# A change to a kernel

A Trainium2 kernel in raw Bass. Each change is traced through the code before it is run; then its result is given, and at the end why.

## The inputs

From the reference program:

~~~python
kernel_name = 'mk_adj_preln_d2_adj_r2_76f7c5'
~~~

The reference program's inputs, by name, type and shape:

~~~text
x: float32 [1354, 256]
adj: int32 [1354, 1354]
L0_gnn_a: float32 [512, 1]
L1_gnn_in_W: float32 [256, 256]
L1_gnn_in_b: float32 [256]
L1_gnn_out_W: float32 [256, 256]
L1_gnn_out_b: float32 [256]
L1_gnn_r_W: float32 [256, 768]
L1_gnn_r_b: float32 [256]
L1_gnn_z_W: float32 [256, 768]
L1_gnn_z_b: float32 [256]
L1_gnn_h_W: float32 [256, 768]
L1_gnn_h_b: float32 [256]
L1_gnn_o1_W: float32 [256, 256]
L1_gnn_o1_b: float32 [256]
L1_gnn_o2_W: float32 [256, 256]
L1_gnn_o2_b: float32 [256]
~~~

## The kernel

This version passes the check below. Parts that the changes do not touch are left out, as marked.

~~~python
from contextlib import ExitStack
import concourse.bass as bass
from concourse import mybir
ALU = mybir.AluOpType
ACT = mybir.ActivationFunctionType
F32 = mybir.dt.float32
F32R = mybir.dt.float32r
I32 = mybir.dt.int32
P = 128
BANK = 512
STEPS = 5
EPS = 1e-5
NEG_BIG = 9000000000000000.0
SLOTS = 11264
Z, R, H = 0, 1, 2
def gat_ggnn_kernel(nc, x, adj, a, in_W, in_b, out_W, out_b, r_W, r_b, z_W, z_b, h_W, h_b,
                    o1_W, o1_b, o2_W, o2_b, out):
    N, DIM = x.shape
    assert DIM == 2 * P and N % 2 == 0
    NT = -(-N // P)
    LAST = N - (NT - 1) * P
    rows = [P] * (NT - 1) + [LAST]
    FT = NT - 1
    G3 = 3 * DIM
    TPC = BANK // P
    starts = list(range(0, N, BANK))
    chunks = [(c0, min(BANK, N - c0)) for c0 in starts]
    NC = len(chunks)
    LC = NC - 1
# ... lines 30 to 33 left out
    x1_dram = nc.dram_tensor("x1_scratch", (N, DIM), F32).ap()
    ctx = ExitStack()
    with ctx:
        base = -(-nc.sbuf_base // 32) * 32
        def place(name, shape, dtype, offset):
            words = 1
            for n in shape[1:]:
                words *= n
            offset += offset % 8
            assert base + offset + 4 * words <= nc.sbuf_usable_end, (name, offset)
            return nc.alloc_sbuf_tensor_at(name, shape, dtype, offset=base + offset, align_bytes=8), \
                offset + 4 * words
        A_rows, at = place("A_rows", [P, NT, N], F32R, 0)
        cols_at = at
        A_cols, at = place("A_cols", [P, NT, N], F32R, at)
        ident, at = place("ident", [P, P], F32, at)
        beta, at = place("beta", [P, 2, 6], F32, at)
        gate_b, at = place("gate_b", [P, 6], F32, at)
        arena = at
        W_hi, at = place("W_hi", [P, 6, G3], F32R, arena)
        W_lo, at = place("W_lo", [P, 6, G3], F32R, at)
        nodes_at = at
        S_hi, lo_at = place("S_hi", [P, NT, DIM], F32R, nodes_at)
        S_lo, at = place("S_lo", [P, NT, DIM], F32R, lo_at)
        ST, at = place("ST", [P, 2, N], F32, at)
        uv_at = at
        UV_hi, at = place("UV_hi", [P, 4, BANK], F32R, at)
        UV_lo, at = place("UV_lo", [P, 4, BANK], F32R, at)
        SC_hi, at = place("SC_hi", [P, 2, BANK], F32R, at)
        SC_lo, at = place("SC_lo", [P, 2, BANK], F32R, at)
        tmp, at = place("tmp", [P, BANK], F32, at)
        degree_at = at
        DEG, at = place("DEG", [P, 2, N], F32, at)
        A_int, at = place("A_int", [P, 2, N], I32, arena)
        scores, at = place("scores", [P, 2, N], F32, at)
        leaky, at = place("leaky", [P, 1, N], F32, at)
        b_row, at = place("b_row", [P, N], F32, at)
        A_sum, at = place("A_sum", [P, N], F32, nodes_at + 2 * NT * DIM * 4)
        PT, at = place("PT", [P, 2, NT, P], F32, nodes_at)
        h, at = place("h", [P, NT, DIM], F32, lo_at)
        product, at = place("product", [P, NT, DIM], F32, nodes_at)
        W_f32, at = place("W_f32", [P, 6, G3], F32, uv_at)
        X, at = place("X", [P, NT, DIM], F32, at)
        assert at <= degree_at + 4 * N
        at = nodes_at + 2 * NT * DIM * 4 + 4 * N
        stats, at = place("stats", [P, NT, 6], F32, at)
        mean_var, at = place("mean_var", [P, NT, 2], F32, at)
        std, at = place("std", [P, NT], F32, at)
        rstd, at = place("rstd", [P, NT], F32, at)
        newton, at = place("newton", [P, NT], F32, at)
        a_col, at = place("a_col", [P, NT], F32, at)
        b_col, at = place("b_col", [P, NT], F32, at)
        row_max, at = place("row_max", [P, NT], F32, at)
        neg_max, at = place("neg_max", [P, NT], F32, at)
        row_sum, at = place("row_sum", [P, NT], F32, at)
        inv_sum, at = place("inv_sum", [P, NT], F32, at)
        ones, at = place("ones", [P, P], F32R, at)
        assert at <= uv_at
        gate_nat, at = place("gate_nat", [P, 3, 2, G3], F32, cols_at)
        gate_T, at = place("gate_T", [P, 4, G3], F32, at)
        msg_nat, at = place("msg_nat", [P, 2, 2, DIM], F32, at)
        msg_bias, at = place("msg_bias", [P, 2, 2], F32, at)
        a_bc, at = place("a_bc", [P, 2, DIM], F32, at)
        assert at <= 2 * cols_at
        o_nat, at = place("o_nat", [P, 2, 2, DIM], F32, 0)
        o_T, at = place("o_T", [P, 2, 2, DIM], F32, at)
        o1_bias, at = place("o1_bias", [P, 2], F32, at)
        o2_bias, at = place("o2_bias", [P, DIM], F32, at)
        x1_back, at = place("x1_back", [P, NT, DIM], F32, at)
        result, at = place("result", [P, NT, DIM], F32, at)
        assert at <= cols_at
        YT, at = place("YT", [P, 2, N], F32, cols_at)
        def f32(ap):
            return ap.bitcast(F32)
        uvp = ctx.enter_context(nc.psum_tensor("uvp", [P, 4, BANK], F32))
        gp = ctx.enter_context(nc.psum_tensor("gp", [P, 4, BANK], F32))
        def sem(name):
            return ctx.enter_context(nc.semaphore(name))
        a_in, msg_in, bias_in = sem("a_in"), sem("msg_in"), sem("bias_in")
        x_in = [sem(f"x_in{q}") for q in range(NC)]
        gate_in = [sem(f"gate_in{g}") for g in range(3)]
        adj_in = [sem("adj_in_even"), sem("adj_in_odd")]
        x1_out, o_in, x1_in, result_out = sem("x1_out"), sem("o_in"), sem("x1_in"), sem("result_out")
        ident_ready = sem("ident_ready")
        var_ready, std_ready = sem("var_ready"), sem("std_ready")
        b_ready, b_full, b_copied, a_ready = sem("b_ready"), sem("b_full"), sem("b_copied"), sem("a_ready")
        wt_full, wt_copied = sem("wt_full"), sem("wt_copied")
        fused_full, fused_copied = sem("fused_full"), sem("fused_copied")
        beta_full, beta_ready = sem("beta_full"), sem("beta_ready")
        converted, summed = sem("converted"), sem("summed")
        at_full, at_copied = sem("at_full"), sem("at_copied")
        leaky_ready, score_ready, prob_ready = sem("leaky_ready"), sem("score_ready"), sem("prob_ready")
        pt_full, pt_copied = sem("pt_full"), sem("pt_copied")
        att_full, x1_ready = sem("att_full"), sem("x1_ready")
        w_hi_ready, w_ready = sem("w_hi_ready"), sem("w_ready")
        ln2_ready, ln2_T_full, st_ready = (sem(n) for n in
                                                        ("ln2_ready", "ln2_T_full", "st_ready"))
        degree_full, degree_ready = sem("degree_full"), sem("degree_ready")
# ... lines 132 to 138 left out
        t_full, t_hi, t_ready = sem("t_full"), sem("t_hi"), sem("t_ready")
# ... lines 140 to 142 left out
        pool_done = sem("pool_done")
        ln2_banks = [uvp[:, 0, :], uvp[:, 1, :], uvp[:, 2, :], uvp[:, 3, :], gp[:, 3, :], uvp[:, 0, :]]
        fills = [list(range(q, min(q + TPC, NT))) for q in range(0, NT, TPC)]
        NF = len(fills)
        block = ctx.enter_context(nc.Block())
        @block.sync
        def _(sp):
            for q in range(NC):
                t0, t1 = chunk_tiles[q][0], min(chunk_tiles[q][-1] + 1, FT)
                sp.dma_start(X[:, t0:t1, :],
                             x[t0 * P:t1 * P, :].rearrange("(t p) d -> p t d", p=P)).then_inc(x_in[q], 16)
            sp.dma_start(X[0:LAST, FT, :], x[FT * P:N, :]).then_inc(x_in[LC], 16)
            sp.dma_start(a_bc[:, :, :].rearrange("p k d -> p (k d)"),
                         a.rearrange("k o -> o k").to_broadcast([P, 2 * DIM])).then_inc(a_in, 16)
            for g, w in ((Z, z_W), (R, r_W), (H, h_W)):
                sp.dma_start(gate_nat[:, g, :, :], w.rearrange("(c p) k -> p c k", p=P)).then_inc(gate_in[g], 16)
            for k, w in enumerate((in_W, out_W)):
                sp.dma_start(msg_nat[:, k, :, :], w.rearrange("(c p) k -> p c k", p=P)).then_inc(msg_in, 16)
            with nc.allow_non_contiguous_dma(reason="256 biases, one to a partition"):
                for k, b in enumerate((in_b, out_b)):
                    sp.dma_start(msg_bias[:, k, :], b.rearrange("(c p) -> p c", p=P)).then_inc(bias_in, 16)
                for g, b in ((Z, z_b), (R, r_b), (H, h_b)):
                    sp.dma_start(gate_b[:, 2 * g:2 * g + 2], b.rearrange("(c p) -> p c", p=P)).then_inc(bias_in, 16)
            for t in range(NT):
                if t >= 2:
                    sp.wait_ge(converted, t - 1)
                sp.dma_start(A_int[0:rows[t], t % 2, :],
                             adj[t * P:t * P + rows[t], :]).then_inc(adj_in[t % 2], 16)
            for t in range(NT):
                sp.wait_ge(x1_ready, t + 1)
                sp.dma_start(x1_dram[t * P:t * P + rows[t], :], X[0:rows[t], t, :]).then_inc(x1_out, 16)
            sp.wait_ge(uv_full, 4 * NC * STEPS)
            for k, w in enumerate((o1_W, o2_W)):
                sp.dma_start(o_nat[:, k, :, :], w.rearrange("(c p) k -> p c k", p=P)).then_inc(o_in, 16)
            with nc.allow_non_contiguous_dma(reason="256 biases, one to a partition"):
                sp.dma_start(o1_bias[:, :], o1_b.rearrange("(c p) -> p c", p=P)).then_inc(o_in, 16)
            sp.dma_start(o2_bias[:, :], o2_b.rearrange("(o m) -> o m", o=1).to_broadcast([P, DIM])).then_inc(x1_in, 16)
            sp.dma_start(x1_back[:, 0:FT, :], x1_dram[0:FT * P, :].rearrange("(t p) d -> p t d", p=P)).then_inc(x1_in, 16)
            sp.dma_start(x1_back[0:LAST, FT, :], x1_dram[FT * P:N, :]).then_inc(x1_in, 16)
            n = 0
            for t in range(0, NT, 2):
                n += 1
                sp.wait_ge(result_ready, min(t + 2, NT))
                if t + 1 < FT:
                    sp.dma_start(out[t * P:(t + 2) * P, :].rearrange("(t p) d -> p t d", p=P),
                                 result[:, t:t + 2, :]).then_inc(result_out, 16)
                else:
                    sp.dma_start(out[t * P:t * P + rows[t], :], result[0:rows[t], t, :]).then_inc(result_out, 16)
                    if t + 1 < NT:
                        n += 1
                        sp.dma_start(out[FT * P:N, :], result[0:LAST, FT, :]).then_inc(result_out, 16)
            sp.wait_ge(result_out, 16 * n)
            sp.wait_ge(x1_out, 16 * NT)
        @block.gpsimd
        def _(pool):
            pool.memset(ident[:, :], 0.0).then_inc(pool_done, 1)
            pool.wait_ge(pool_done, 1)
            pool.affine_select(out=ident[:, :], in_=ident[:, :], compare_op=ALU.not_equal, fill=1.0,
                               base=0, pattern=[[-1, P]], channel_multiplier=1).then_inc(ident_ready, 1)
            pool.memset(f32(ones[:, :]), 1.0).then_inc(ident_ready, 1)
            for t in range(NT):
                p = rows[t]
                pool.wait_ge(converted, t + 1)
                src = f32(A_rows[0:p, t, :])
                if t == 0:
                    pool.tensor_copy(A_sum[0:p, :], src).then_inc(summed, 1)
                else:
                    pool.wait_ge(summed, t)
                    pool.tensor_tensor(A_sum[0:p, :], A_sum[0:p, :], src, ALU.add).then_inc(summed, 1)
        @block.scalar
        def _(act):
            act.wait_ge(var_ready, 1)
            act.activation(std[:, :], mean_var[:, :, 1], ACT.Sqrt).then_inc(std_ready, 1)
            for f in range(9):
# ... lines 217 to 219 left out
                kk = 2 * pair if pair < 2 else 4
                act.activation(dst[:, kk:kk + 2, g * DIM:(g + 1) * DIM],
                               gp[:, f % 4, :].rearrange("p (k m) -> p k m", k=2), ACT.Copy).then_inc(wt_copied, 1)
            for q, tiles in enumerate(fills):
                n = min(N, (tiles[-1] + 1) * P) - tiles[0] * P
                act.wait_ge(b_full, q + 1)
                act.activation(b_row[:, tiles[0] * P:tiles[0] * P + n], uvp[:, q, 0:n], ACT.Copy).then_inc(b_copied, 1)
            for kt in range(4):
                act.wait_ge(fused_full, 2 * kt + 1)
                act.activation(W_f32[:, kt, 0:BANK], uvp[:, kt, :], ACT.Copy).then_inc(fused_copied, 1)
                act.wait_ge(fused_full, 2 * kt + 2)
                act.activation(W_f32[:, kt, BANK:G3], gp[:, kt, 0:G3 - BANK], ACT.Copy).then_inc(fused_copied, 1)
            act.wait_ge(beta_full, 1)
            act.activation(beta[:, :, :].rearrange("p k m -> p (k m)"), uvp[:, 3, 0:12], ACT.Copy).then_inc(beta_ready, 1)
            def columns(t):
                p = rows[t]
                for q, tiles in enumerate(fills):
                    act.wait_ge(at_full, NF * t + q + 1)
                    full = [k for k in tiles if k < FT]
                    last = act.activation(A_cols[:, full[0]:full[-1] + 1, t * P:t * P + p],
                                          gp[:, q, 0:len(full) * P].rearrange("p (k i) -> p k i", i=P)[:, :, 0:p],
                                          ACT.Copy)
                    if FT in tiles:
                        last = act.activation(A_cols[0:LAST, FT, t * P:t * P + p],
                                              gp[0:LAST, q, (FT - tiles[0]) * P:(FT - tiles[0]) * P + p],
                                              ACT.Copy)
                    last.then_inc(at_copied, 1)
            def leaky_scores(t):
                if t >= 1:
                    act.wait_ge(score_ready, t)
                act.activation(leaky[0:rows[t], 0, :], b_row[0:rows[t], :], ACT.Identity,
                               bias=a_col[0:rows[t], t:t + 1]).then_inc(leaky_ready, 1)
            act.wait_ge(b_copied, NF)
            act.wait_ge(a_ready, 1)
            leaky_scores(0)
            columns(0)
            columns(1)
            for t in range(NT):
# ... lines 258 to 286 left out
            for c, (c0, n) in enumerate(chunks):
                act.wait_ge(degree_full, c + 1)
                act.activation(DEG[:, 1, c0:c0 + n], gp[:, c, 0:n], ACT.Copy).then_inc(degree_ready, 1)
            act.wait_ge(degree_full, 2 * NC)
            for f in range(2 * NC):
                c, m = divmod(f, 2)
                c0, n = chunks[c]
                bank = ln2_banks[f][:, 0:n]
                act.wait_ge(ln2_T_full, f + 1)
                act.activation(ST[:, m, c0:c0 + n], bank, ACT.Relu).then_inc(st_ready, 1)
            act.wait_ge(w_ready, 3)
            act.wait_ge(x1_out, 16 * NT)
            for c, (c0, n) in enumerate(chunks):
                act.activation(DEG[:, 0, c0:c0 + n], gp[:, c, 0:n], ACT.Copy).then_inc(degree_ready, 1)
            with act.Fori(0, STEPS) as step:
# ... lines 302 to 338 left out
        def _(dve):
            chain = [0]
            def then(instruction):
                chain[0] += 1
                instruction.then_inc(dve_done, 1)
                dve.wait_ge(dve_done, chain[0])
            def statistics(tiles):
                for t in tiles:
                    last = dve.bn_stats(stats[0:rows[t], t, :], X[0:rows[t], t, :])
                then(last)
                for t in tiles:
                    last = dve.bn_aggr(mean_var[0:rows[t], t, :], stats[0:rows[t], t, :])
                return last
            def reciprocal_deviation(turn):
                dve.tensor_scalar(mean_var[:, :, 1], mean_var[:, :, 1], EPS, None, ALU.add).then_inc(var_ready, 1)
                dve.wait_ge(std_ready, turn)
                then(dve.reciprocal(rstd[:, :], std[:, :]))
                then(dve.tensor_tensor(newton[:, :], rstd[:, :], rstd[:, :], ALU.mult))
                then(dve.tensor_tensor(newton[:, :], newton[:, :], mean_var[:, :, 1], ALU.mult))
                then(dve.tensor_scalar(newton[:, :], newton[:, :], -0.5, 1.5, ALU.mult, ALU.add))
                then(dve.tensor_tensor(rstd[:, :], rstd[:, :], newton[:, :], ALU.mult))
            def normalise(t):
                p = rows[t]
                return dve.tensor_scalar(h[0:p, t, :], X[0:p, t, :], mean_var[0:p, t, 0:1], rstd[0:p, t:t + 1],
                                         ALU.subtract, ALU.mult)
            then(dve.memset(mean_var[:, :, :], 1.0))
            for q, tiles in enumerate(chunk_tiles):
                dve.wait_ge(x_in[q], 32 if q == LC else 16)
                last = statistics(tiles)
            then(last)
            reciprocal_deviation(1)
            for t in range(NT):
                last = normalise(t)
            then(last)
            dve.tensor_scalar(h[:, 0:FT, :], h[:, 0:FT, :], 0.0, None, ALU.max)
            then(dve.tensor_scalar(h[0:LAST, FT, :], h[0:LAST, FT, :], 0.0, None, ALU.max))
            def convert(t):
                p = rows[t]
                dve.wait_ge(adj_in[t % 2], 16 * (t // 2 + 1))
                dve.tensor_copy(A_rows[0:p, t, :], A_int[0:p, t % 2, :]).then_inc(converted, 1)
            dve.wait_ge(a_in, 16)
            for half, col, ready in ((1, b_col, b_ready), (0, a_col, a_ready)):
                for t in range(NT):
                    p = rows[t]
                    last = dve.tensor_tensor_reduce(product[0:p, t, :], h[0:p, t, :], a_bc[0:p, half, :], 1.0, 0.0,
                                                    ALU.mult, ALU.add, col[0:p, t:t + 1])
                last.then_inc(ready, 1)
                dve.wait_ge(ready, 1)
            convert(0)
            convert(1)
            def score(t):
                p = rows[t]
                s = scores[0:p, t % 2, :]
                dve.wait_ge(converted, t + 1)
                if t >= 2:
                    dve.wait_ge(pt_full, NF * (t - 1))
                then(dve.tensor_scalar(s, f32(A_rows[0:p, t, :]), 0.0, NEG_BIG, ALU.is_le, ALU.mult))
                dve.wait_ge(leaky_ready, t + 1)
                then(dve.scalar_tensor_tensor(leaky[0:p, 0, :], leaky[0:p, 0, :], 0.01, leaky[0:p, 0, :],
                                              ALU.mult, ALU.max))
                then(dve.tensor_tensor_reduce(s, leaky[0:p, 0, :], s, 1.0, -3.0e38,
                                              ALU.subtract, ALU.max, row_max[0:p, t:t + 1]))
                dve.tensor_scalar(neg_max[0:p, t:t + 1], row_max[0:p, t:t + 1], -1.0, None,
                                  ALU.mult).then_inc(score_ready, 1)
            def residual(t):
                p = rows[t]
                bank = uvp[0:p, 3, 0:DIM] if t % 2 == 0 else gp[0:p, 3, 0:DIM]
                dve.wait_ge(prob_ready, t + 1)
                then(dve.reciprocal(inv_sum[0:p, t:t + 1], row_sum[0:p, t:t + 1]))
                dve.wait_ge(att_full, t + 1)
                last = dve.scalar_tensor_tensor(X[0:p, t, :], bank, inv_sum[0:p, t:t + 1], X[0:p, t, :],
                                                ALU.mult, ALU.add)
                last.then_inc(x1_ready, 1)
                dve.wait_ge(x1_ready, t + 1)
                return statistics([t])
            score(0)
            for t in range(NT):
                if t + 2 < NT:
                    convert(t + 2)
                if t + 1 < NT:
                    score(t + 1)
                if t >= 1:
                    residual(t - 1)
            then(residual(NT - 1))
            reciprocal_deviation(2)
            dve.wait_ge(att_full, NT)
            for t in range(NT):
                last = normalise(t)
            then(last)
            early = len(early_tiles)
            dve.tensor_scalar(S_hi[:, 0:early, :], h[:, 0:early, :], 0.0, None, ALU.max).then_inc(ln2_ready, 1)
            for g in range(3):
                cols = slice(g * DIM, (g + 1) * DIM)
                dve.wait_ge(w_hi_ready, g + 1)
                dve.tensor_tensor(W_lo[:, :, cols], W_f32[:, :, cols], f32(W_hi[:, :, cols]),
                                  ALU.subtract).then_inc(w_ready, 1)
            dve.wait_ge(ln2_T_full, 2 * NC)
            dve.wait_ge(ln2_ready, 1)
            dve.scalar_tensor_tensor(S_lo[:, 0:early, :], h[:, 0:early, :], 0.0, f32(S_hi[:, 0:early, :]),
                                     ALU.max, ALU.subtract).then_inc(t_ready, 1)
            dve.wait_ge(w_ready, 3)
            dve.wait_ge(x1_out, 16 * NT)
            dve.wait_ge(st_ready, 2 * NC)
# ... lines 442 to 521 left out
        def _(pe):
            pe.wait_ge(ident_ready, 2)
            for f in range(9):
# ... lines 525 to 529 left out
                for kk in range(2):
                    for m in range(2):
                        k0 = (2 * pair + kk) * P
                        last = pe.transpose(gp[:, f % 4, kk * DIM + m * P:kk * DIM + (m + 1) * P],
                                            gate_nat[:, g, m, k0:k0 + P], ident[:, :])
                last.then_inc(wt_full, 1)
            pe.wait_ge(b_ready, 1)
            for q, tiles in enumerate(fills):
                for t in tiles:
                    p = rows[t]
                    last = pe.matmul(uvp[:, q, (t - tiles[0]) * P:(t - tiles[0]) * P + p],
                                     b_col[0:p, t:t + 1].to_broadcast([p, P]), ident[0:p, 0:p],
                                     start=True, stop=True)
                last.then_inc(b_full, 1)
            pe.wait_ge(msg_in, 32)
            pe.wait_ge(wt_copied, 9)
            pe.wait_ge(b_copied, NF)
            for kt in range(4):
                k, half = divmod(kt, 2)
                for bank, c0, n in ((uvp, 0, BANK), (gp, BANK, G3 - BANK)):
                    for tt in range(2):
                        last = pe.matmul(bank[:, kt, 0:n], msg_nat[:, k, tt, half * P:(half + 1) * P],
                                         gate_T[:, 2 * k + tt, c0:c0 + n], start=(tt == 0), stop=(tt == 1))
                    last.then_inc(fused_full, 1)
            pe.wait_ge(bias_in, 16 * 5)
            pe.wait_ge(fused_copied, 8)
            for k in range(2):
                for mt in range(6):
                    for tt in range(2):
                        last = pe.matmul(uvp[:, 3, 6 * k + mt:6 * k + mt + 1],
                                         gate_T[:, 2 * k + tt, mt * P:(mt + 1) * P],
                                         msg_bias[:, k, tt:tt + 1], start=(tt == 0), stop=(tt == 1))
            last.then_inc(beta_full, 1)
            pe.wait_ge(beta_ready, 1)
            def transpose_adjacency(t):
                p = rows[t]
                pe.wait_ge(converted, t + 1)
                for q, tiles in enumerate(fills):
                    if t >= 1:
                        pe.wait_ge(at_copied, NF * (t - 1) + q + 1)
                    for k in tiles:
                        last = pe.transpose(gp[0:rows[k], q, (k - tiles[0]) * P:(k - tiles[0]) * P + p],
                                            f32(A_rows[0:p, t, k * P:k * P + rows[k]]), ident[0:p, 0:p])
                    last.then_inc(at_full, 1)
            transpose_adjacency(0)
            transpose_adjacency(1)
            for t in range(NT):
                p = rows[t]
                pe.wait_ge(prob_ready, t + 1)
                for q, tiles in enumerate(fills):
                    if t >= 1:
                        pe.wait_ge(pt_copied, NF * (t - 1) + q + 1)
                    for k in tiles:
                        last = pe.transpose(uvp[0:rows[k], q, (k - tiles[0]) * P:(k - tiles[0]) * P + p],
                                            scores[0:p, t % 2, k * P:k * P + rows[k]], ident[0:p, 0:p])
                    last.then_inc(pt_full, 1)
                if t + 2 < NT:
                    transpose_adjacency(t + 2)
                if t >= 2:
                    pe.wait_ge(x1_ready, t - 1)
                bank = uvp[0:p, 3, 0:DIM] if t % 2 == 0 else gp[0:p, 3, 0:DIM]
                for k in range(NT):
                    if k % TPC == 0:
                        pe.wait_ge(pt_copied, NF * t + k // TPC + 1)
# ... lines 594 to 597 left out
            for c, (c0, n) in enumerate(chunks):
                for t in range(NT):
                    last = pe.matmul(gp[:, c, 0:n], ones[0:rows[t], :], A_cols[0:rows[t], t, c0:c0 + n],
                                     start=(t == 0), stop=(t == NT - 1))
                last.then_inc(degree_full, 1)
            pe.wait_ge(summed, NT)
            for c, (c0, n) in enumerate(chunks):
                pe.wait_ge(degree_ready, c + 1)
                pe.matmul(gp[:, c, 0:n], f32(ones[:, :]), A_sum[:, c0:c0 + n],
                          start=True, stop=True).then_inc(degree_full, 1)
            pe.wait_ge(ln2_ready, 1)
            for f in range(2 * NC):
                c, m = divmod(f, 2)
# ... lines 611 to 615 left out
                for t in chunk_tiles[c]:
                    p = rows[t]
                    i0 = t * P - chunks[c][0]
                    last = pe.transpose(bank[:, i0:i0 + p], h[0:p, t, m * P:(m + 1) * P], ident[0:p, 0:p])
                last.then_inc(ln2_T_full, 1)
            pe.wait_ge(st_ready, 2 * NC)
            with pe.Fori(0, STEPS) as step:
                def propagate(b, c, tiles, first, final):
                    c0, n = chunks[c]
                    m = b % 2
                    A = A_cols if b < 2 else A_rows
# ... lines 627 to 634 left out
                def transpose_state(bank, tiles, column=0):
                    for i, t in enumerate(tiles):
                        p = rows[t]
                        for m in range(2):
                            ins = pe.transpose(bank[0:p, i * DIM + m * P:i * DIM + (m + 1) * P],
                                               ST[:, m, t * P:t * P + p], ident[:, :])
                    ins.then_inc(t_full, 1)
                def gate(bank, n, g, m, operands, first, final):
                    cols = slice(g * DIM + m * P, g * DIM + (m + 1) * P)
# ... lines 644 to 690 left out
            for k in range(2):
                for c in range(2):
                    for m in range(2):
                        last = pe.transpose(uvp[:, k, c * DIM + m * P:c * DIM + (m + 1) * P],
                                            o_nat[:, k, m, c * P:(c + 1) * P], ident[:, :])
                last.then_inc(oT_full, 1)
            pe.wait_ge(oT_copied, 2)
            pe.wait_ge(updated, 6 * STEPS + 1)
# ... lines 699 to 716 left out
_INS = ['x', 'adj', 'L0_gnn_a', 'L1_gnn_in_W', 'L1_gnn_in_b', 'L1_gnn_out_W', 'L1_gnn_out_b', 'L1_gnn_r_W',
        'L1_gnn_r_b', 'L1_gnn_z_W', 'L1_gnn_z_b', 'L1_gnn_h_W', 'L1_gnn_h_b', 'L1_gnn_o1_W', 'L1_gnn_o1_b',
        'L1_gnn_o2_W', 'L1_gnn_o2_b']
def kernel(**inputs):
    import numpy as _np
    import concourse.bacc as _bacc
    from concourse import mybir as _mybir
    from concourse.bass_utils import run_bass_kernel_spmd as _run
    nc = _bacc.Bacc("TRN2", target_bir_lowering=False, num_devices=1, dynamic_dma_scratch_size=256)
    arrays, args = {}, []
    for name in _INS:
        a = _np.ascontiguousarray(inputs[name])
        arrays[f"in_{name}_dram"] = a
        args.append(nc.dram_tensor(f"in_{name}_dram", a.shape, _mybir.dt.from_np(a.dtype), kind="ExternalInput").ap())
    args.append(nc.dram_tensor("out_0_dram", inputs['x'].shape, _mybir.dt.float32, kind="ExternalOutput").ap())
# ... lines 732 to 735 left out
~~~

## The check

Each version is built for the chip and then run in the instruction-level simulator with its race detector on. The run must end, and the outputs must be finite and agree with the reference within bounds. A version can fail by a data race, a semaphore race, a deadlock, NaN or inf, wrong values, a read of memory that it has not written, or a refusal by the build. The simulator fills memory that was never written with NaN and refuses most reads of bytes that still belong to an earlier tile. The race detector takes semaphore waits and drains, with what follows from them, as order. Queue order serves between TensorE's matmuls and transposes, except in the row-tile case below; on another engine it does not order a compute instruction's write after an earlier compute instruction's read, whatever the distance. It also counts as data races, when nothing orders them, two engines on one PSUM bank and 32-partition quadrant, reads included; two matmuls from different row tiles of one tiling mode into one bank and quadrant; and two Pool instructions in which different Q7 cores both read or both write the same 16 partitions, the cores being counted from each operand's start partition. A wait on an engine's compute instruction covers its earlier compute instructions. Most reads of SBUF or PSUM bytes last written under another tensor's name are refused, padding included.

## Change 1, to the kernel above

~~~diff
--- before.py
+++ after.py
@@ -46,7 +46,8 @@
         A_rows, at = place("A_rows", [P, NT, N], F32R, 0)
         cols_at = at
         A_cols, at = place("A_cols", [P, NT, N], F32R, at)
-        ident, at = place("ident", [P, P], F32, at)
+        ident_r, at = place("ident_r", [P, P], F32R, at)
+        ones, at = place("ones", [P, P], F32R, at)
         beta, at = place("beta", [P, 2, 6], F32, at)
         gate_b, at = place("gate_b", [P, 6], F32, at)
         arena = at
@@ -64,11 +65,10 @@
         tmp, at = place("tmp", [P, BANK], F32, at)
         degree_at = at
         DEG, at = place("DEG", [P, 2, N], F32, at)
-        A_int, at = place("A_int", [P, 2, N], I32, arena)
-        scores, at = place("scores", [P, 2, N], F32, at)
+        scores, at = place("scores", [P, 2, N], F32, arena)
         leaky, at = place("leaky", [P, 1, N], F32, at)
         b_row, at = place("b_row", [P, N], F32, at)
-        A_sum, at = place("A_sum", [P, N], F32, nodes_at + 2 * NT * DIM * 4)
+        A_sum, at = place("A_sum", [P, N], F32, at)
         PT, at = place("PT", [P, 2, NT, P], F32, nodes_at)
         h, at = place("h", [P, NT, DIM], F32, lo_at)
         product, at = place("product", [P, NT, DIM], F32, nodes_at)
@@ -87,12 +87,12 @@
         neg_max, at = place("neg_max", [P, NT], F32, at)
         row_sum, at = place("row_sum", [P, NT], F32, at)
         inv_sum, at = place("inv_sum", [P, NT], F32, at)
-        ones, at = place("ones", [P, P], F32R, at)
         assert at <= uv_at
         gate_nat, at = place("gate_nat", [P, 3, 2, G3], F32, cols_at)
         gate_T, at = place("gate_T", [P, 4, G3], F32, at)
         msg_nat, at = place("msg_nat", [P, 2, 2, DIM], F32, at)
-        msg_bias, at = place("msg_bias", [P, 2, 2], F32, at)
+        msg_bias, at = place("msg_bias", [P, 2, DIM], F32, at)
+        bias_product, at = place("bias_product", [P, 12, DIM], F32, at)
         a_bc, at = place("a_bc", [P, 2, DIM], F32, at)
         assert at <= 2 * cols_at
         o_nat, at = place("o_nat", [P, 2, 2, DIM], F32, 0)
@@ -105,22 +105,22 @@
         YT, at = place("YT", [P, 2, N], F32, cols_at)
         def f32(ap):
             return ap.bitcast(F32)
+        ident = f32(ident_r[:, :])
         uvp = ctx.enter_context(nc.psum_tensor("uvp", [P, 4, BANK], F32))
         gp = ctx.enter_context(nc.psum_tensor("gp", [P, 4, BANK], F32))
         def sem(name):
             return ctx.enter_context(nc.semaphore(name))
-        a_in, msg_in, bias_in = sem("a_in"), sem("msg_in"), sem("bias_in")
+        a_in, msg_in, bias_in, gate_b_in = sem("a_in"), sem("msg_in"), sem("bias_in"), sem("gate_b_in")
         x_in = [sem(f"x_in{q}") for q in range(NC)]
         gate_in = [sem(f"gate_in{g}") for g in range(3)]
-        adj_in = [sem("adj_in_even"), sem("adj_in_odd")]
+        adj_in = [sem(f"adj_in{t}") for t in range(NT)]
         x1_out, o_in, x1_in, result_out = sem("x1_out"), sem("o_in"), sem("x1_in"), sem("result_out")
         ident_ready = sem("ident_ready")
         var_ready, std_ready = sem("var_ready"), sem("std_ready")
         b_ready, b_full, b_copied, a_ready = sem("b_ready"), sem("b_full"), sem("b_copied"), sem("a_ready")
         wt_full, wt_copied = sem("wt_full"), sem("wt_copied")
         fused_full, fused_copied = sem("fused_full"), sem("fused_copied")
-        beta_full, beta_ready = sem("beta_full"), sem("beta_ready")
-        converted, summed = sem("converted"), sem("summed")
+        beta_ready, h_ready, summed = sem("beta_ready"), sem("h_ready"), sem("summed")
         at_full, at_copied = sem("at_full"), sem("at_copied")
         leaky_ready, score_ready, prob_ready = sem("leaky_ready"), sem("score_ready"), sem("prob_ready")
         pt_full, pt_copied = sem("pt_full"), sem("pt_copied")
@@ -147,27 +147,25 @@
         block = ctx.enter_context(nc.Block())
         @block.sync
         def _(sp):
+            gates = ((Z, z_W, z_b), (R, r_W, r_b), (H, h_W, h_b))
             for q in range(NC):
                 t0, t1 = chunk_tiles[q][0], min(chunk_tiles[q][-1] + 1, FT)
                 sp.dma_start(X[:, t0:t1, :],
                              x[t0 * P:t1 * P, :].rearrange("(t p) d -> p t d", p=P)).then_inc(x_in[q], 16)
-            sp.dma_start(X[0:LAST, FT, :], x[FT * P:N, :]).then_inc(x_in[LC], 16)
-            sp.dma_start(a_bc[:, :, :].rearrange("p k d -> p (k d)"),
-                         a.rearrange("k o -> o k").to_broadcast([P, 2 * DIM])).then_inc(a_in, 16)
-            for g, w in ((Z, z_W), (R, r_W), (H, h_W)):
+                if q == 0:
+                    sp.dma_start(a_bc[:, :, :].rearrange("p k d -> p (k d)"),
+                                 a.rearrange("k o -> o k").to_broadcast([P, 2 * DIM])).then_inc(a_in, 16)
+                if q == LC:
+                    sp.dma_start(X[0:LAST, FT, :], x[FT * P:N, :]).then_inc(x_in[LC], 16)
+                g, w, _ = gates[q]
                 sp.dma_start(gate_nat[:, g, :, :], w.rearrange("(c p) k -> p c k", p=P)).then_inc(gate_in[g], 16)
             for k, w in enumerate((in_W, out_W)):
                 sp.dma_start(msg_nat[:, k, :, :], w.rearrange("(c p) k -> p c k", p=P)).then_inc(msg_in, 16)
+            for k, b in enumerate((in_b, out_b)):
+                sp.dma_start(msg_bias[:, k, :], b.rearrange("(o m) -> o m", o=1).to_broadcast([P, DIM])).then_inc(bias_in, 16)
             with nc.allow_non_contiguous_dma(reason="256 biases, one to a partition"):
-                for k, b in enumerate((in_b, out_b)):
-                    sp.dma_start(msg_bias[:, k, :], b.rearrange("(c p) -> p c", p=P)).then_inc(bias_in, 16)
-                for g, b in ((Z, z_b), (R, r_b), (H, h_b)):
-                    sp.dma_start(gate_b[:, 2 * g:2 * g + 2], b.rearrange("(c p) -> p c", p=P)).then_inc(bias_in, 16)
-            for t in range(NT):
-                if t >= 2:
-                    sp.wait_ge(converted, t - 1)
-                sp.dma_start(A_int[0:rows[t], t % 2, :],
-                             adj[t * P:t * P + rows[t], :]).then_inc(adj_in[t % 2], 16)
+                for g, _, b in gates:
+                    sp.dma_start(gate_b[:, 2 * g:2 * g + 2], b.rearrange("(c p) -> p c", p=P)).then_inc(gate_b_in, 16)
             for t in range(NT):
                 sp.wait_ge(x1_ready, t + 1)
                 sp.dma_start(x1_dram[t * P:t * P + rows[t], :], X[0:rows[t], t, :]).then_inc(x1_out, 16)
@@ -195,14 +193,17 @@
             sp.wait_ge(x1_out, 16 * NT)
         @block.gpsimd
         def _(pool):
-            pool.memset(ident[:, :], 0.0).then_inc(pool_done, 1)
+            pool.memset(ident, 0.0).then_inc(pool_done, 1)
             pool.wait_ge(pool_done, 1)
-            pool.affine_select(out=ident[:, :], in_=ident[:, :], compare_op=ALU.not_equal, fill=1.0,
+            pool.affine_select(out=ident_r[:, :], in_=ident, compare_op=ALU.not_equal, fill=1.0,
                                base=0, pattern=[[-1, P]], channel_multiplier=1).then_inc(ident_ready, 1)
             pool.memset(f32(ones[:, :]), 1.0).then_inc(ident_ready, 1)
-            for t in range(NT):
-                p = rows[t]
-                pool.wait_ge(converted, t + 1)
+            pool.wait_ge(gate_in[H], 16)
+            for t in range(NT):
+                pool.dma_start(A_rows[0:rows[t], t, :], adj[t * P:t * P + rows[t], :]).then_inc(adj_in[t], 16)
+            for t in range(NT):
+                p = rows[t]
+                pool.wait_ge(adj_in[t], 16)
                 src = f32(A_rows[0:p, t, :])
                 if t == 0:
                     pool.tensor_copy(A_sum[0:p, :], src).then_inc(summed, 1)
@@ -220,17 +221,30 @@
                 kk = 2 * pair if pair < 2 else 4
                 act.activation(dst[:, kk:kk + 2, g * DIM:(g + 1) * DIM],
                                gp[:, f % 4, :].rearrange("p (k m) -> p k m", k=2), ACT.Copy).then_inc(wt_copied, 1)
-            for q, tiles in enumerate(fills):
-                n = min(N, (tiles[-1] + 1) * P) - tiles[0] * P
-                act.wait_ge(b_full, q + 1)
-                act.activation(b_row[:, tiles[0] * P:tiles[0] * P + n], uvp[:, q, 0:n], ACT.Copy).then_inc(b_copied, 1)
-            for kt in range(4):
+            def fused(kt):
                 act.wait_ge(fused_full, 2 * kt + 1)
                 act.activation(W_f32[:, kt, 0:BANK], uvp[:, kt, :], ACT.Copy).then_inc(fused_copied, 1)
                 act.wait_ge(fused_full, 2 * kt + 2)
                 act.activation(W_f32[:, kt, BANK:G3], gp[:, kt, 0:G3 - BANK], ACT.Copy).then_inc(fused_copied, 1)
-            act.wait_ge(beta_full, 1)
-            act.activation(beta[:, :, :].rearrange("p k m -> p (k m)"), uvp[:, 3, 0:12], ACT.Copy).then_inc(beta_ready, 1)
+            def leaky_scores(t):
+                if t >= 1:
+                    act.wait_ge(score_ready, t)
+                act.activation(leaky[0:rows[t], 0, :], b_row[0:rows[t], :], ACT.Identity,
+                               bias=a_col[0:rows[t], t:t + 1]).then_inc(leaky_ready, 1)
+            fused(0)
+            for q, tiles in enumerate(fills):
+                n = min(N, (tiles[-1] + 1) * P) - tiles[0] * P
+                act.wait_ge(b_full, q + 1)
+                act.activation(b_row[:, tiles[0] * P:tiles[0] * P + n], uvp[:, q + 1, 0:n], ACT.Copy).then_inc(b_copied, 1)
+            act.wait_ge(b_copied, NF)
+            act.wait_ge(a_ready, 1)
+            leaky_scores(0)
+            for t in range(NT):
+                p = rows[t]
+                act.activation(h[0:p, t, :], h[0:p, t, :], ACT.Identity,
+                               scale=rstd[0:p, t:t + 1]).then_inc(h_ready, 1)
+            for kt in range(1, 4):
+                fused(kt)
             def columns(t):
                 p = rows[t]
                 for q, tiles in enumerate(fills):
@@ -244,14 +258,7 @@
                                               gp[0:LAST, q, (FT - tiles[0]) * P:(FT - tiles[0]) * P + p],
                                               ACT.Copy)
                     last.then_inc(at_copied, 1)
-            def leaky_scores(t):
-                if t >= 1:
-                    act.wait_ge(score_ready, t)
-                act.activation(leaky[0:rows[t], 0, :], b_row[0:rows[t], :], ACT.Identity,
-                               bias=a_col[0:rows[t], t:t + 1]).then_inc(leaky_ready, 1)
-            act.wait_ge(b_copied, NF)
-            act.wait_ge(a_ready, 1)
-            leaky_scores(0)
+            act.wait_ge(beta_ready, 12)
             columns(0)
             columns(1)
             for t in range(NT):
@@ -287,7 +294,6 @@
             for c, (c0, n) in enumerate(chunks):
                 act.wait_ge(degree_full, c + 1)
                 act.activation(DEG[:, 1, c0:c0 + n], gp[:, c, 0:n], ACT.Copy).then_inc(degree_ready, 1)
-            act.wait_ge(degree_full, 2 * NC)
             for f in range(2 * NC):
                 c, m = divmod(f, 2)
                 c0, n = chunks[c]
@@ -295,6 +301,7 @@
                 act.wait_ge(ln2_T_full, f + 1)
                 act.activation(ST[:, m, c0:c0 + n], bank, ACT.Relu).then_inc(st_ready, 1)
             act.wait_ge(w_ready, 3)
+            act.wait_ge(degree_full, 2 * NC)
             act.wait_ge(x1_out, 16 * NT)
             for c, (c0, n) in enumerate(chunks):
                 act.activation(DEG[:, 0, c0:c0 + n], gp[:, c, 0:n], ACT.Copy).then_inc(degree_ready, 1)
@@ -349,47 +356,59 @@
                 for t in tiles:
                     last = dve.bn_aggr(mean_var[0:rows[t], t, :], stats[0:rows[t], t, :])
                 return last
+            def deviation():
+                dve.tensor_scalar(mean_var[:, :, 1], mean_var[:, :, 1], EPS, None, ALU.add).then_inc(var_ready, 1)
             def reciprocal_deviation(turn):
-                dve.tensor_scalar(mean_var[:, :, 1], mean_var[:, :, 1], EPS, None, ALU.add).then_inc(var_ready, 1)
                 dve.wait_ge(std_ready, turn)
                 then(dve.reciprocal(rstd[:, :], std[:, :]))
                 then(dve.tensor_tensor(newton[:, :], rstd[:, :], rstd[:, :], ALU.mult))
                 then(dve.tensor_tensor(newton[:, :], newton[:, :], mean_var[:, :, 1], ALU.mult))
                 then(dve.tensor_scalar(newton[:, :], newton[:, :], -0.5, 1.5, ALU.mult, ALU.add))
                 then(dve.tensor_tensor(rstd[:, :], rstd[:, :], newton[:, :], ALU.mult))
+            def apply_a(half, col, t):
+                p = rows[t]
+                return dve.tensor_tensor_reduce(product[0:p, t, :], h[0:p, t, :], a_bc[0:p, half, :], 1.0, 0.0,
+                                                ALU.mult, ALU.add, col[0:p, t:t + 1])
             def normalise(t):
                 p = rows[t]
                 return dve.tensor_scalar(h[0:p, t, :], X[0:p, t, :], mean_var[0:p, t, 0:1], rstd[0:p, t:t + 1],
                                          ALU.subtract, ALU.mult)
+            dve.memset(a_col[:, :], 0.0)
+            dve.memset(b_col[:, :], 0.0)
             then(dve.memset(mean_var[:, :, :], 1.0))
+            dve.wait_ge(a_in, 16)
             for q, tiles in enumerate(chunk_tiles):
                 dve.wait_ge(x_in[q], 32 if q == LC else 16)
-                last = statistics(tiles)
+                then(statistics(tiles))
+                if q == LC:
+                    deviation()
+                for t in tiles:
+                    p = rows[t]
+                    last = dve.tensor_scalar(h[0:p, t, :], X[0:p, t, :], mean_var[0:p, t, 0:1], 0.0,
+                                             ALU.subtract, ALU.max)
+                then(last)
+                for t in tiles:
+                    last = apply_a(1, b_col, t)
             then(last)
             reciprocal_deviation(1)
-            for t in range(NT):
-                last = normalise(t)
+            dve.tensor_tensor(b_col[:, :], b_col[:, :], rstd[:, :], ALU.mult).then_inc(b_ready, 1)
+            for t in range(NT):
+                last = apply_a(0, a_col, t)
             then(last)
-            dve.tensor_scalar(h[:, 0:FT, :], h[:, 0:FT, :], 0.0, None, ALU.max)
-            then(dve.tensor_scalar(h[0:LAST, FT, :], h[0:LAST, FT, :], 0.0, None, ALU.max))
-            def convert(t):
-                p = rows[t]
-                dve.wait_ge(adj_in[t % 2], 16 * (t // 2 + 1))
-                dve.tensor_copy(A_rows[0:p, t, :], A_int[0:p, t % 2, :]).then_inc(converted, 1)
-            dve.wait_ge(a_in, 16)
-            for half, col, ready in ((1, b_col, b_ready), (0, a_col, a_ready)):
-                for t in range(NT):
-                    p = rows[t]
-                    last = dve.tensor_tensor_reduce(product[0:p, t, :], h[0:p, t, :], a_bc[0:p, half, :], 1.0, 0.0,
-                                                    ALU.mult, ALU.add, col[0:p, t:t + 1])
-                last.then_inc(ready, 1)
-                dve.wait_ge(ready, 1)
-            convert(0)
-            convert(1)
+            dve.tensor_tensor(a_col[:, :], a_col[:, :], rstd[:, :], ALU.mult).then_inc(a_ready, 1)
+            dve.wait_ge(bias_in, 32)
+            for g in range(3):
+                dve.wait_ge(gate_in[g], 16)
+                for k in range(2):
+                    for m in range(2):
+                        i = 2 * g + m
+                        dve.tensor_tensor_reduce(bias_product[:, 6 * k + i, :], gate_nat[:, g, m, k * DIM:(k + 1) * DIM],
+                                                 msg_bias[:, k, :], 1.0, 0.0, ALU.mult, ALU.add,
+                                                 beta[:, k, i:i + 1]).then_inc(beta_ready, 1)
             def score(t):
                 p = rows[t]
                 s = scores[0:p, t % 2, :]
-                dve.wait_ge(converted, t + 1)
+                dve.wait_ge(adj_in[t], 16)
                 if t >= 2:
                     dve.wait_ge(pt_full, NF * (t - 1))
                 then(dve.tensor_scalar(s, f32(A_rows[0:p, t, :]), 0.0, NEG_BIG, ALU.is_le, ALU.mult))
@@ -413,13 +432,12 @@
                 return statistics([t])
             score(0)
             for t in range(NT):
-                if t + 2 < NT:
-                    convert(t + 2)
                 if t + 1 < NT:
                     score(t + 1)
                 if t >= 1:
                     residual(t - 1)
             then(residual(NT - 1))
+            deviation()
             reciprocal_deviation(2)
             dve.wait_ge(att_full, NT)
             for t in range(NT):
@@ -427,15 +445,17 @@
             then(last)
             early = len(early_tiles)
             dve.tensor_scalar(S_hi[:, 0:early, :], h[:, 0:early, :], 0.0, None, ALU.max).then_inc(ln2_ready, 1)
+            dve.wait_ge(ln2_T_full, 2 * LC)
+            dve.wait_ge(ln2_ready, 1)
+            dve.scalar_tensor_tensor(S_lo[:, 0:early, :], h[:, 0:early, :], 0.0, f32(S_hi[:, 0:early, :]),
+                                     ALU.max, ALU.subtract).then_inc(t_ready, 1)
             for g in range(3):
                 cols = slice(g * DIM, (g + 1) * DIM)
+                if g == 0:
+                    dve.wait_ge(degree_full, 2 * NC)
                 dve.wait_ge(w_hi_ready, g + 1)
                 dve.tensor_tensor(W_lo[:, :, cols], W_f32[:, :, cols], f32(W_hi[:, :, cols]),
                                   ALU.subtract).then_inc(w_ready, 1)
-            dve.wait_ge(ln2_T_full, 2 * NC)
-            dve.wait_ge(ln2_ready, 1)
-            dve.scalar_tensor_tensor(S_lo[:, 0:early, :], h[:, 0:early, :], 0.0, f32(S_hi[:, 0:early, :]),
-                                     ALU.max, ALU.subtract).then_inc(t_ready, 1)
             dve.wait_ge(w_ready, 3)
             dve.wait_ge(x1_out, 16 * NT)
             dve.wait_ge(st_ready, 2 * NC)
@@ -531,45 +551,39 @@
                     for m in range(2):
                         k0 = (2 * pair + kk) * P
                         last = pe.transpose(gp[:, f % 4, kk * DIM + m * P:kk * DIM + (m + 1) * P],
-                                            gate_nat[:, g, m, k0:k0 + P], ident[:, :])
+                                            gate_nat[:, g, m, k0:k0 + P], ident)
                 last.then_inc(wt_full, 1)
-            pe.wait_ge(b_ready, 1)
-            for q, tiles in enumerate(fills):
-                for t in tiles:
-                    p = rows[t]
-                    last = pe.matmul(uvp[:, q, (t - tiles[0]) * P:(t - tiles[0]) * P + p],
-                                     b_col[0:p, t:t + 1].to_broadcast([p, P]), ident[0:p, 0:p],
-                                     start=True, stop=True)
-                last.then_inc(b_full, 1)
-            pe.wait_ge(msg_in, 32)
-            pe.wait_ge(wt_copied, 9)
-            pe.wait_ge(b_copied, NF)
-            for kt in range(4):
+            def fuse(kt):
                 k, half = divmod(kt, 2)
                 for bank, c0, n in ((uvp, 0, BANK), (gp, BANK, G3 - BANK)):
                     for tt in range(2):
                         last = pe.matmul(bank[:, kt, 0:n], msg_nat[:, k, tt, half * P:(half + 1) * P],
                                          gate_T[:, 2 * k + tt, c0:c0 + n], start=(tt == 0), stop=(tt == 1))
                     last.then_inc(fused_full, 1)
-            pe.wait_ge(bias_in, 16 * 5)
+            pe.wait_ge(msg_in, 32)
+            pe.wait_ge(wt_copied, 9)
+            fuse(0)
+            pe.wait_ge(b_ready, 1)
+            for q, tiles in enumerate(fills):
+                for t in tiles:
+                    p = rows[t]
+                    last = pe.matmul(uvp[:, q + 1, (t - tiles[0]) * P:(t - tiles[0]) * P + p],
+                                     b_col[0:p, t:t + 1].to_broadcast([p, P]), f32(ident_r[0:p, 0:p]),
+                                     start=True, stop=True)
+                last.then_inc(b_full, 1)
+            for kt in range(1, 4):
+                pe.wait_ge(b_copied, kt)
+                fuse(kt)
             pe.wait_ge(fused_copied, 8)
-            for k in range(2):
-                for mt in range(6):
-                    for tt in range(2):
-                        last = pe.matmul(uvp[:, 3, 6 * k + mt:6 * k + mt + 1],
-                                         gate_T[:, 2 * k + tt, mt * P:(mt + 1) * P],
-                                         msg_bias[:, k, tt:tt + 1], start=(tt == 0), stop=(tt == 1))
-            last.then_inc(beta_full, 1)
-            pe.wait_ge(beta_ready, 1)
             def transpose_adjacency(t):
                 p = rows[t]
-                pe.wait_ge(converted, t + 1)
+                pe.wait_ge(adj_in[t], 16)
                 for q, tiles in enumerate(fills):
                     if t >= 1:
                         pe.wait_ge(at_copied, NF * (t - 1) + q + 1)
                     for k in tiles:
-                        last = pe.transpose(gp[0:rows[k], q, (k - tiles[0]) * P:(k - tiles[0]) * P + p],
-                                            f32(A_rows[0:p, t, k * P:k * P + rows[k]]), ident[0:p, 0:p])
+                        last = pe.transpose(gp[0:rows[k], q, (k - tiles[0]) * P:(k - tiles[0]) * P + p].bitcast(F32R),
+                                            A_rows[0:p, t, k * P:k * P + rows[k]], ident_r[0:p, 0:p])
                     last.then_inc(at_full, 1)
             transpose_adjacency(0)
             transpose_adjacency(1)
@@ -581,12 +595,14 @@
                         pe.wait_ge(pt_copied, NF * (t - 1) + q + 1)
                     for k in tiles:
                         last = pe.transpose(uvp[0:rows[k], q, (k - tiles[0]) * P:(k - tiles[0]) * P + p],
-                                            scores[0:p, t % 2, k * P:k * P + rows[k]], ident[0:p, 0:p])
+                                            scores[0:p, t % 2, k * P:k * P + rows[k]], f32(ident_r[0:p, 0:p]))
                     last.then_inc(pt_full, 1)
                 if t + 2 < NT:
                     transpose_adjacency(t + 2)
                 if t >= 2:
                     pe.wait_ge(x1_ready, t - 1)
+                if t == 0:
+                    pe.wait_ge(h_ready, NT)
                 bank = uvp[0:p, 3, 0:DIM] if t % 2 == 0 else gp[0:p, 3, 0:DIM]
                 for k in range(NT):
                     if k % TPC == 0:
@@ -600,11 +616,6 @@
                     last = pe.matmul(gp[:, c, 0:n], ones[0:rows[t], :], A_cols[0:rows[t], t, c0:c0 + n],
                                      start=(t == 0), stop=(t == NT - 1))
                 last.then_inc(degree_full, 1)
-            pe.wait_ge(summed, NT)
-            for c, (c0, n) in enumerate(chunks):
-                pe.wait_ge(degree_ready, c + 1)
-                pe.matmul(gp[:, c, 0:n], f32(ones[:, :]), A_sum[:, c0:c0 + n],
-                          start=True, stop=True).then_inc(degree_full, 1)
             pe.wait_ge(ln2_ready, 1)
             for f in range(2 * NC):
                 c, m = divmod(f, 2)
@@ -616,8 +627,13 @@
                 for t in chunk_tiles[c]:
                     p = rows[t]
                     i0 = t * P - chunks[c][0]
-                    last = pe.transpose(bank[:, i0:i0 + p], h[0:p, t, m * P:(m + 1) * P], ident[0:p, 0:p])
+                    last = pe.transpose(bank[:, i0:i0 + p], h[0:p, t, m * P:(m + 1) * P], f32(ident_r[0:p, 0:p]))
                 last.then_inc(ln2_T_full, 1)
+            pe.wait_ge(summed, NT)
+            for c, (c0, n) in enumerate(chunks):
+                pe.wait_ge(degree_ready, c + 1)
+                pe.matmul(gp[:, c, 0:n], f32(ones[:, :]), A_sum[:, c0:c0 + n],
+                          start=True, stop=True).then_inc(degree_full, 1)
             pe.wait_ge(st_ready, 2 * NC)
             with pe.Fori(0, STEPS) as step:
                 def propagate(b, c, tiles, first, final):
@@ -637,7 +653,7 @@
                         p = rows[t]
                         for m in range(2):
                             ins = pe.transpose(bank[0:p, i * DIM + m * P:i * DIM + (m + 1) * P],
-                                               ST[:, m, t * P:t * P + p], ident[:, :])
+                                               ST[:, m, t * P:t * P + p], ident)
                     ins.then_inc(t_full, 1)
                 def gate(bank, n, g, m, operands, first, final):
                     cols = slice(g * DIM + m * P, g * DIM + (m + 1) * P)
@@ -692,7 +708,7 @@
                 for c in range(2):
                     for m in range(2):
                         last = pe.transpose(uvp[:, k, c * DIM + m * P:c * DIM + (m + 1) * P],
-                                            o_nat[:, k, m, c * P:(c + 1) * P], ident[:, :])
+                                            o_nat[:, k, m, c * P:(c + 1) * P], ident)
                 last.then_inc(oT_full, 1)
             pe.wait_ge(oT_copied, 2)
             pe.wait_ge(updated, 6 * STEPS + 1)
@@ -722,7 +738,7 @@
     import concourse.bacc as _bacc
     from concourse import mybir as _mybir
     from concourse.bass_utils import run_bass_kernel_spmd as _run
-    nc = _bacc.Bacc("TRN2", target_bir_lowering=False, num_devices=1, dynamic_dma_scratch_size=256)
+    nc = _bacc.Bacc("TRN2", target_bir_lowering=False, num_devices=1, dynamic_dma_scratch_size=1024)
     arrays, args = {}, []
     for name in _INS:
         a = _np.ascontiguousarray(inputs[name])
~~~

### Trace

1. The diff in order.
- Placement: `ident` F32 becomes `ident_r` F32R with an f32 view. `ones` moves before `beta`. `A_int` goes, `scores` starts the arena, and `A_sum` follows `b_row`.
- `msg_bias` widens to [P, 2, DIM], and `bias_product` is new in the `A_cols` region.
- Semaphores: `gate_b_in`, per-tile `adj_in` and `h_ready` are new. `converted` and `beta_full` go.
- sync: the load order changes, `msg_bias` is broadcast, `gate_b` signals `gate_b_in`, and the `adj` loads leave.
- gpsimd: casting `adj` DMAs write `A_rows`.
- scalar: `fused(0)` comes before the `b_row` copies, `h` is scaled in place, and there is a wait for `beta_ready` 12.
- vector: LN1 is split, `beta` is made by reductions, and the `S_lo`/`W_lo` order is swapped.
- tensor: `fuse` and `b` are reordered, `uvp[:, q + 1]` is used, adjacency transposes are F32R, and the second degree pass moves later. The DMA scratch is 1024.

2. Sizes. `ln2_banks` has six entries for `range(2 * NC)` and `gates[q]` has three, so NC = 3 fits both and NF = 3. N then lies above 1024. The input list gives N = 1354, so NT = 11 and the sum against `2 * cols_at` can be formed; the builder's end of space is not printed. The contents are 18432 + 12288 + 4096 + 2048 + 12288 + 2048 = 51200 bytes against NT*N*4 = 59576, which fits. The end of space stays open.

3. Arena. `scores` takes 8N bytes, `leaky` 4N, `b_row` 4N and `A_sum` 16N to 20N. `W_hi` takes 18432 bytes and `W_lo` the next 18432. Can `W_lo` overwrite `A_sum` before the second degree matmul reads it? `if g == 0: dve.wait_ge(degree_full, 2 * NC)` precedes the first `W_lo` write, and `degree_full` 6 is the last `A_sum` matmul. That closes for `W_lo`. The `W_hi` writer is in omitted lines.

4. Adjacency. `pool.dma_start(A_rows[0:rows[t], t, :], adj[...])` casts int32 to F32R. The Trainium skill's DMA page allows a cast only from GpSimd, which is the issuer here. Each tile has its own semaphore, and the readers on DVE, PE and Pool wait for `adj_in[t]` 16. `A_rows` at 0 to `cols_at` does not meet `gate_nat` at `cols_at`, and `o_nat` comes after the steps. Closed.

5. Identity. `memset(ident)` is awaited through `pool_done`, and `affine_select` then writes the same tensor as F32R. PE waits `ident_ready` 2. The adjacency transpose has F32R input, identity and output view. Its counts are even, since N is even, and the bank is under the name `gp`. Closed.

6. LN1. For q = 0, 1, 2: `then(statistics(tiles))`, `h = max(X - mean, 0)`, `then(last)`, then `apply_a(1, b_col, t)`. On q = 2, `deviation()` writes column 1 of `mean_var` while the subtraction reads column 0, so the bytes are distinct. `rstd` is positive, so scaling after the maximum gives the same value. The memsets of `a_col` and `b_col` are covered by the `then` on the next memset. `then(last)` precedes each final multiply by `rstd`. Closed.

7. ACT scales `h` in place after `a_ready` 1, whose increment follows all DVE reads of `h`. PE attention waits `h_ready` NT at t = 0. The later DVE rewrite of `rstd` comes after `att_full`, which follows `h_ready`. Does ACT's read of `rstd` race with it? No: `residual` has `dve.wait_ge(att_full, t + 1)`.

8. Banks for `b`. `fuse(0)` uses `uvp` 0 and `gp` 0 after `wt_copied` 9. The `b` matmuls use `uvp` 1, 2 and 3. `fuse(1)` waits `b_copied` 1, `fuse(2)` 2 and `fuse(3)` 3, which matches q + 1 = kt. ACT copies in the same order: `fused(0)`, three rows, then `fused(1..3)`. No cycle. `fused_copied` 8 precedes the adjacency transposes into `gp`.

9. `beta`. DVE waits `bias_in` 32 (two DMAs) and each `gate_in[g]` 16, and issues 3*2*2 = 12 reductions, each into its own `bias_product` slot and `beta` column. ACT's `beta_ready` 12 precedes `columns(0)`, which overwrites this region with `A_cols`. PE's reads of `gate_T` and `msg_nat` ended before `fused_full` 8, which ACT waited for. Closed.

10. `gate_b`. The old loads incremented `bias_in`, and `pe.wait_ge(bias_in, 16 * 5)` led through `beta_full` to ACT. The new lines read `sp.dma_start(gate_b[:, 2 * g:2 * g + 2], ...).then_inc(gate_b_in, 16)`. Which instruction waits for `gate_b_in`? No added line does. The name is new, so an unchanged omitted line cannot name it. Hunk offsets (+7, then +19, +18, +20, +14, +16, +11, +16) run on without a gap, so no hunk that changes the line count is hidden. `dve.wait_ge(bias_in, 32)` now covers only `msg_bias`.

11. Does another wait order it? `act.wait_ge(x1_out, 16 * NT)` waits for later DMAs from the same SP queue. The Trainium skill's DMA page says that completion is not FIFO per issuing engine and that a kernel author's order is the DMA's own completion semaphore. It also says that a semaphore write lands after earlier writes of that SDMA engine, so on the chip sixteen full engine completions may well cover the old load. The race detector takes semaphore waits as order, and this load's semaphore has none. In time the load lands long before use, so values would be right. The reader of `gate_b`, in the steps (`gate` is partly left out), is by its shape and name a per-partition bias. An unordered write and read of the same bytes remain.

12. Second degree pass. PE waits `degree_ready` c + 1, which ACT gives before its ST copies. `ln2` uses `uvp` and `gp` 3, so it does not touch `gp` 0 to 2. DVE's `W_lo` waits for `degree_full` 6, and PE needs nothing from `w_ready` there. ACT's `w_ready` 3 follows. No cycle.

13. `S_lo[:, 0:early]` overlaps `h` at the same tile offsets. The wait is now `ln2_T_full` 4, covering the transposes of the first two chunks. It holds if `early_tiles` is those chunks, and that definition is omitted.

14. Weighing. Most rearrangements close with a named wait. The `gate_b` loads lost the wait that went with the removed bias matmul, and `gate_b_in` is counted but never awaited. The only saving path is order within the DMA queue through `x1_out`, which is not a wait on that transfer. The forecast is a data race on `gate_b`. What remains for a pass is that the detector might take the later DMAs' completion as covering it.

Verdict before the run: it fails with a data race (chance of passing: 35 in 100).

### Result

The version passed the check.

## Why change 1 passed

A near version failed with a data race:

~~~text
RaceCondition: Single-core race (core 0)
READ(ones_85) without proper synchronization with prior op WRITE(ST_58) which is Activation instruction #151, but this READ is only synchronized with Activation instructions through #150.
Prior Instruction I-492 : ACT Activation wait:S[ln2_T_full]>=2 out=[dt.float32@ST_58_set+1354:[[2708, 128], [1, 512]]] in=[dt.float32@uvp_set+512:[[2048, 128], [1, 512]], 0, 1, 0] func=ActivationFunctionType.Relu  update:S[st_ready]++1
[cut]
~~~

From that version to this one:

~~~diff
--- before.py
+++ after.py
@@ -48,4 +48,5 @@
         A_cols, at = place("A_cols", [P, NT, N], F32R, at)
         ident_r, at = place("ident_r", [P, P], F32R, at)
+        ones, at = place("ones", [P, P], F32R, at)
         beta, at = place("beta", [P, 2, 6], F32, at)
         gate_b, at = place("gate_b", [P, 6], F32, at)
@@ -87,5 +88,4 @@
         row_sum, at = place("row_sum", [P, NT], F32, at)
         inv_sum, at = place("inv_sum", [P, NT], F32, at)
-        ones, at = place("ones", [P, P], F32R, at)
         assert at <= uv_at
         gate_nat, at = place("gate_nat", [P, 3, 2, G3], F32, cols_at)
~~~

The change lets the second degree matmuls, which read `f32(ones[:, :])`, run after the LN2 transposes. It also moves `act.wait_ge(degree_full, 2 * NC)` below the `ACT.Relu` writes of `ST`, so nothing printed now holds those writes back until the matmuls finish. The layout keeps this correct: `ones` is placed between `ident_r` and `beta`, ahead of `arena`, so `ST` does not cover it.

In the near version `ones` follows `inv_sum`. That list starts at `nodes_at + 2 * NT * DIM * 4 + 4 * N`, exactly where `ST[:, 1, :]` starts, and ends before `uv_at`. The message names READ(`ones_85`) against WRITE(`ST_58`) at offset 1354 with 512 columns: `f = 1`, `m = 1`, chunk 0, so N = 1354. The read was synchronized only through Activation #150, and the write is #151. The reader is likely the second degree matmul. The two differing hunks only move `ones`.

The kernel before the change kept `ones` under `ST` too. There the matmuls stood before the transposes, and ACT waited for `degree_full` 6 before writing `ST`. The deciding rule is the check's: a read and a write of the same bytes need order. The address overlap comes from the code.

On a chip. No chip run of this version is shown, and a pass in the simulator leaves that open.

The trace in hindsight. No step followed `ones`. Step 1 noted that it moves before `beta`; step 12 examined banks and cycles, but not the matmul's operands against the `ST` writes. The old placement after `inv_sum`, with the moved `act.wait_ge(degree_full, 2 * NC)`, would have shown why it had to move.

Step 10 was right that nothing waits for `gate_b_in`. Step 11 went wrong over `gate_b`: it stated the covering order and then dismissed it. Step 14 built its forecast of a data race on that. ACT and DVE wait `x1_out` for `16 * NT`, the full total. The earlier `x1_out` DMAs span 128 partitions, so all 16 engines post strongly ordered increments after the `gate_b` loads, which the Trainium skill says land after earlier writes of that SDMA engine. The loads needed no wait on `gate_b_in`.

Step 3 left `W_hi` open. With the message's N = 1354, `A_sum` starts 21664 bytes into the arena, beyond `W_hi`'s 18432.

To carry over. When a change moves a reader later and relaxes the wait that held back a writer, check each operand's address range against that writer's buffer. Before calling a dropped DMA wait a race, check whether a full-count wait on later DMAs from the same queue covers every engine that carried the load.
